# A change to a kernel

A Trainium2 kernel in raw Bass. Each change is traced through the code before it is run; then its result is given, and at the end why.

## The inputs

From the reference program:

~~~python
kernel_name = 'mk_conv_attn_hybrid_d4_conv_nchw128_r4_ca248a'
~~~

The reference program's inputs, by name, type and shape:

~~~text
x: float32 [16, 32, 16, 16]
L0_conv_A: float32 [16, 16]
L0_conv_Bm: float32 [16, 64]
L0_conv_Cm: float32 [64, 16]
L0_conv_D: float32 [64]
L0_conv_W_in: float32 [64, 32]
L0_conv_b_in: float32 [64]
L0_conv_W_out: float32 [32, 64]
L0_conv_b_out: float32 [32]
L0_conv_gamma: float32 [32]
L0_conv_beta: float32 [32]
L1_conv_w1: float32 [16, 32]
L1_conv_b1: float32 [16]
L1_conv_a1: float32 []
L1_conv_w2: float32 [16, 32]
L1_conv_b2: float32 [16]
L1_conv_a2: float32 []
L1_conv_wa: float32 [32, 32]
L1_conv_ba: float32 [32]
L1_conv_aa: float32 []
L2_attn_wq: float32 [32, 32]
L2_attn_wk: float32 [32, 32]
L2_attn_wv: float32 [32, 32]
L2_attn_wo: float32 [32, 32]
L2_attn_lora_A_q: float32 [8, 32]
L2_attn_lora_B_q: float32 [32, 8]
L2_attn_lora_A_k: float32 [8, 32]
L2_attn_lora_B_k: float32 [32, 8]
L2_attn_lora_A_v: float32 [8, 32]
L2_attn_lora_B_v: float32 [32, 8]
L2_ffn_W: float32 [32, 32]
L2_ffn_V: float32 [32, 32]
L2_ffn_gamma: float32 [32]
L2_ffn_beta: float32 [32]
L3_attn_fwd_in_proj: float32 [32, 164]
L3_attn_fwd_conv_w: float32 [96, 4]
L3_attn_fwd_conv_b: float32 [96]
L3_attn_fwd_A_log: float32 [4]
L3_attn_fwd_dt_bias: float32 [4]
L3_attn_fwd_D: float32 [4]
L3_attn_fwd_norm_w: float32 [64]
L3_attn_fwd_out_proj: float32 [64, 32]
L3_attn_bwd_in_proj: float32 [32, 164]
L3_attn_bwd_conv_w: float32 [96, 4]
L3_attn_bwd_conv_b: float32 [96]
L3_attn_bwd_A_log: float32 [4]
L3_attn_bwd_dt_bias: float32 [4]
L3_attn_bwd_D: float32 [4]
L3_attn_bwd_norm_w: float32 [64]
L3_attn_bwd_out_proj: float32 [64, 32]
L3_ffn_ffn_w1: float32 [33, 19, 32, 128]
L3_ffn_ffn_b1: float32 [33, 19, 128]
L3_ffn_ffn_w2: float32 [33, 19, 128, 32]
L3_ffn_ffn_b2: float32 [33, 19, 32]
L3_ffn_wq: float32 [33, 19, 32, 32]
L3_ffn_wk: float32 [33, 19, 32, 32]
L3_ffn_wv: float32 [33, 19, 32, 32]
L3_ffn_wo: float32 [33, 19, 32, 32]
L3_ffn_attn_mask: bool [33, 19]
L3_ffn_ffn_mask: bool [33, 19]
~~~

## The kernel

This version passes the check below. Parts that the changes do not touch are left out, as marked.

~~~python
from contextlib import ExitStack
import numpy as np
import concourse.bass as bass
from concourse import mybir
ALU = mybir.AluOpType
ACT = mybir.ActivationFunctionType
F32 = mybir.dt.float32
BF16 = mybir.dt.bfloat16
U32 = mybir.dt.uint32
I32 = mybir.dt.int32
AX = mybir.AxisListType.X
P = 128
B, C, T = 16, 32, 256
G = P // C
J = B // G
N = J * T
HALF = N // 2
TT = T // P
HEADS = 4
HD = C // HEADS
E2 = 2 * C
NS = 16
PH = E2 // HEADS
K = 4
NB, NOPS, HID = 33, 19, 128
ARENA = 29696
STATES = B * (T + 1)
BANKS = 8
STEP_BANK = HALF // B
assert BANKS * STEP_BANK == T
UNITS = 3 * B
STEPS = (4, 3, 3)
assert np.prod(STEPS) >= NB
EPS = 1e-5
MASKED = -1e30
ROWS = 2 * G * HEADS
WEIGHTS = [
    ("ident", P), ("centre", P), ("avg_by_group", G), ("block", P), ("eps", 1), ("one", 1),
    ("L0_W_in", P), ("L0_BmT", P), ("L0_AT", P), ("L0_Cm", P), ("L0_W_outT", P),
    ("L0_D", 1), ("L0_b_in", 1), ("L0_W_inT", E2), ("L0_beta", 1), ("L0_gamma", 1), ("L0_b_out", 1),
    ("L1_w1T", P), ("L1_w2T", P), ("L1_waT", P),
    ("L1_b1", 1), ("L1_b2", 1), ("L1_ba", 1), ("L1_a1", 1), ("L1_a2", 1), ("L1_aa", 1),
    ("neg_ident", P), ("ones32", C), ("group_mask", G),
    ("L2_wqT", P), ("L2_wkT", P), ("L2_wvT", P),
    ("L2_A_q", P), ("L2_A_k", P), ("L2_A_v", P), ("L2_B_qT", P), ("L2_B_kT", P), ("L2_B_vT", P),
    ("cos", T), ("sin", T), ("head_mask", G * HEADS), ("L2_wo_by_head", C),
    ("F_WT", P), ("F_VT", P), ("F_gamma", 1), ("F_beta", 1), ("avg_g", P),
    ("M_dtW", 2 * ROWS), ("M_dt_bias", 1), ("M_A_log", 1), ("M_sign", 1),
    ("key_rows", G), ("query_ones", G), ("query_rows", HEADS), ("key_minus_ones", HEADS), ("avg_e", 2 * C),
]
for _d in ("fwd", "bwd"):
    WEIGHTS += [(f"{_d}_proj", E2 + 2 * NS), (f"{_d}_taps", E2 + 2 * NS), (f"{_d}_z", 2 * P), (f"{_d}_bx", 1),
                (f"{_d}_bB", 1), (f"{_d}_bC", 1), (f"{_d}_D", 1), (f"{_d}_norm", 1), (f"{_d}_out", 2 * C)]
COL = {}
NW = 0
for _n, _w in WEIGHTS:
    COL[_n] = (NW, _w)
    NW += _w
CONSTS = [("identb", P), ("zeros", P), ("mask_above", P), ("mask_below", P), ("zeros2", P)]
CCOL = {}
NC = 0
for _n, _w in CONSTS:
    CCOL[_n] = (NC, _w)
    NC += _w
def hybrid_block(nc, x, weights, consts, w1, b1, w2, b2, wq, wk, wv, wo, attn_mask, ffn_mask, out):
    with ExitStack() as ctx:
        def sb(name, shape, dt=F32):
            return ctx.enter_context(nc.sbuf_tensor(name, shape, dt))
        class Signals(dict):
            def __missing__(self, what):
                self[what] = ctx.enter_context(nc.semaphore("s_" + what.replace(" ", "_")))
                return self[what]
        s = Signals()
        class Chain:
            def __init__(self, eng, sem):
                self.eng, self.sem, self.n = eng, sem, 0
            def __call__(self, ins):
                self.n += 1
                ins.then_inc(self.sem, 1)
                self.eng.wait_ge(self.sem, self.n)
        ps = ctx.enter_context(nc.psum_tensor("ps", [P, 8, HALF], F32))
        wsb = sb("wsb", [P, NW])
        csb = sb("csb", [P, NC], BF16)
        def W(name, rows=P):
            at, w = COL[name]
            return wsb[0:rows, at:at + w]
        def CB(name, rows=P):
            at, w = CCOL[name]
            return csb[0:rows, at:at + w]
        def CB_pair(first, second):
            assert CCOL[first][0] + CCOL[first][1] == CCOL[second][0]
            return csb[:, CCOL[first][0]:CCOL[second][0] + CCOL[second][1]]
        def banks(a, b):
            return ps[:, a:b, :].rearrange("p a b -> p (a b)")
        X = sb("X", [P, N])
        xc = sb("xc", [P, N])
        sq = sb("sq", [P, N])
        sigma = sb("sigma", [P, J * TT * G])
        xn = sb("xn", [P, N])
        u_w = sb("u_w", [P, P])
        g1 = sb("g1", [P, P])
        g2 = sb("g2", [P, P])
        d_wout = sb("d_wout", [E2, P])
        z_b = sb("z_b", [E2, 1])
        u_b = sb("u_b", [P, 1])
        o_b = sb("o_b", [P, 1])
        bn6 = sb("bn6", [P, J, 6])
        mv = sb("mv", [P, J, 2])
        rstd = sb("rstd", [P, J])
        prob = sb("prob", [P, 2, 3 * HALF])
        prob6 = prob[:].rearrange("p a (b c) -> p (a b) c", c=HALF)
        oat = sb("oat", [P, N])
        lora = sb("lora", [P, 3, P])
        den = sb("den", [P, N])
        vt = sb("vt", [P, J * TT, P])
        arena = sb("arena", [P, ARENA])
        states = arena[:, ARENA - STATES:].rearrange("p (g j t) -> p g j t", g=G, j=J)
        class Arena:
            def __init__(self):
                self.at = 0
            def __call__(self, *dims):
                n = int(np.prod(dims))
                v = arena[:, self.at:self.at + n]
                self.at += n
                assert self.at <= ARENA - STATES
                names = " ".join("abcd"[:len(dims)])
                if len(dims) == 1:
                    return v
                return v.rearrange(f"p ({names}) -> p {names}", **dict(zip("abcd", dims)))
        at = Arena()
        pr = at(3, N)
        pm = at(3, N)
        e2z = at(G, J, T)
        by_query1 = at(3, HALF)
        softmax1 = at(3, 4, TT)
        at = Arena()
        wqkv = sb("wqkv", [P, 3, P])
        wrot = sb("wrot", [P, 2, P])
        qk = at(2, N)
        qrs = at(N)
        kz = at(G * HEADS, J, T)
        by_query = at(3, HALF)
        softmax = at(3, 4, HEADS)
        nm = sb("nm", [P, 2, P], BF16)
        fst = sb("fst", [P, 8])
        at = Arena()
        xs = at(J, G, T + K - 1)
        wx = at(2, E2)
        wbc = at(2, 2, C)
        wout = at(2, 2 * C)
        xf = at(J, 2 * T)
        xdt = at(J * TT, G, HEADS, 2 * PH)
        bp = at(N)
        cp = at(N)
        bz = at(G, J, T)
        drow = bz.rearrange("p a b c -> p a (b c)")
        dtt = at(J * TT, 2 * ROWS)
        zf = at(J, 2 * T)
        yg = at(J, 2 * T)
        decay = at(3, HALF)
        gram = at(3, HALF)
        cs = at(J, T + 1)
        c3 = sb("c3", [P, J, T + 1], BF16)
        by_token = sb("by_token", [P, HEADS * N], BF16)
        low = lambda t: t.bitcast(BF16).rearrange("p (a n) -> p a n", n=N)
        key_side = ((low(xc[:]), low(sq[:])), (low(den[:]), low(vt[:].rearrange("p a b -> p (a b)"))))
        prob_flat = prob[:].rearrange("p a b -> p (a b)")
        query_side = (by_token[:].rearrange("p (h n) -> p h n", h=HEADS), low(prob_flat[:, 0:2 * N]))
        projected = prob_flat[:, 2 * N:3 * N]
        xr = x.rearrange("(j g) c h w -> (g c) j (h w)", g=G)
        Xj = X[:].rearrange("p (j t) -> p j t", j=J)
        def halves(t):
            return [t[:, h * HALF:(h + 1) * HALF] for h in range(2)]
        def norm_tensor(pe, n):
            for h in range(2):
                pe.wait_ge(s["X ready"], n + 1)
                nc.tensor.matmul(ps[:, h, :], W("centre"), halves(X)[h], start=True, stop=True).then_inc(s["centred"], 1)
            for h in range(2):
                pe.wait_ge(s["squares"], 2 * n + h + 1)
                for jt in range(h * 4, h * 4 + 4):
                    mm = nc.tensor.matmul(ps[:, 6 + h, jt * G:(jt + 1) * G], sq[:, jt * P:(jt + 1) * P], W("avg_by_group"),
                                          start=True, stop=True)
                mm.then_inc(s["variance"], 1)
            for h in range(2):
                pe.wait_ge(s["1/sigma"], 2 * n + h + 1)
                for jt in range(h * 4, h * 4 + 4):
                    mm = nc.tensor.matmul(ps[:, 2 + h, (jt % 4) * P:(jt % 4 + 1) * P],
                                          sq[:, jt * P:(jt + 1) * P], W("ident"),
                                          start=True, stop=True)
                mm.then_inc(s["1/sigma rows"], 1)
        def norm_vector(dve, n):
            for h in range(2):
                dve.wait_ge(s["squares"], 2 * n + h + 1)
                nc.vector.tensor_copy(halves(xc)[h], ps[:, h, :]).then_inc(s["centred copy"], 1)
            for h in range(2):
                dve.wait_ge(s["sigma"], 2 * n + h + 1)
                cols = sigma[:, h * 4 * G:(h + 1) * 4 * G]
                nc.vector.reciprocal(cols, cols).then_inc(s["1/sigma by token"], 1)
                dve.wait_ge(s["1/sigma by token"], 2 * n + h + 1)
                nc.vector.tensor_copy(halves(sq)[h].rearrange("p (a c) -> p a c", c=C),
                                      cols.unsqueeze(2).to_broadcast([P, 4 * G, C])).then_inc(s["1/sigma"], 1)
            for h in range(2):
                dve.wait_ge(s["1/sigma rows"], 2 * n + h + 1)
                dve.wait_ge(s["centred copy"], 2 * n + h + 1)
                nc.vector.tensor_tensor(halves(xn)[h], halves(xc)[h], ps[:, 2 + h, :], ALU.mult).then_inc(s["normalised"], 1)
        def norm_scalar(act, n):
            act.preload_act_table(ACT.Sqrt)
            for h in range(2):
                act.wait_ge(s["centred"], 2 * n + h + 1)
                nc.scalar.activation(halves(sq)[h], ps[:, h, :], ACT.Square).then_inc(s["squares"], 1)
            for h in range(2):
                act.wait_ge(s["variance"], 2 * n + h + 1)
                cols = slice(h * 4 * G, (h + 1) * 4 * G)
                nc.scalar.activation(sigma[:, cols], ps[:, 6 + h, cols], ACT.Sqrt, bias=W("eps")).then_inc(s["sigma"], 1)
        xnj = xn[:].rearrange("p (j t) -> p j t", j=J)
        def bank_fill(n, k, g, rows, w_in):
            mm = nc.tensor.matmul(ps[0:rows, k, g * P:(g + 1) * P], w_in[:, C * g:C * g + rows],
                                  xnj[:, :, STEP_BANK * k:STEP_BANK * (k + 1)], start=(g == 0), stop=True, skip_group_check=True)
            if g == G - 1:
                mm.then_inc(s["bank filled"], 1)
        def bank_out(k, g, rows, w_out):
            mm = nc.tensor.matmul(ps[C * g:C * g + C, k, 0:P], w_out, states[0:rows, g, :, STEP_BANK * k + 1:STEP_BANK * (k + 1) + 1],
                                  start=True, stop=True)
            if g == G - 1:
                mm.then_inc(s["bank out"], 1)
        def step_columns(k, rows, t):
            return ps[0:rows, k, :].rearrange("p (b t) -> p b t", t=STEP_BANK)[:, :, t]
        def recur_tensor(pe, n, rows, w_in, w_state, w_out):
            for t in range(T):
                k, r = t // STEP_BANK, t % STEP_BANK
                if r == 0 and n == 0:
                    pe.wait_ge(s["bank biased"], k + 1)
                if t > 0:
                    pe.wait_ge(s["state"], n * T + t)
                nc.tensor.matmul(step_columns(k, rows, r), w_state, states[0:rows, :, :, t].rearrange("p g j -> p (g j)"),
                                 start=False, stop=True, skip_group_check=True).then_inc(s["pre-state"], 1)
                if k > 0 and r in (4, 7, 10, 13):
                    bank_out(k - 1, (r - 4) // 3, rows, w_out)
                if k < BANKS - 1 and r in (17, 20, 23, 26):
                    if n == 0 and k + 1 == 6 and r == 17:
                        pe.wait_ge(s["L0 skip added"], 2)
                    if n == 1 and STEP_BANK * (k + 1) == P and r == 17:
                        pe.wait_ge(s["F input"], 2)
                    bank_fill(n, k + 1, (r - 17) // 3, rows, w_in)
            pe.wait_ge(s["state"], (n + 1) * T)
            for g in range(G):
                bank_out(BANKS - 1, g, rows, w_out)
        def recur_scalar(act, n, rows, func):
            for t in range(T):
                act.wait_ge(s["pre-state"], n * T + t + 1)
                nc.scalar.activation(states[0:rows, :, :, t + 1].rearrange("p g j -> p (g j)"),
                                     step_columns(t // STEP_BANK, rows, t % STEP_BANK), func).then_inc(s["state"], 1)
        def add_bank_out(dve, n, k):
            dve.wait_ge(s["bank out"], BANKS * n + k + 1)
            cols = Xj[:, :, STEP_BANK * k:STEP_BANK * (k + 1)]
            return nc.vector.tensor_tensor(cols, cols, ps[:, k, 0:P].rearrange("p (j t) -> p j t", j=J), ALU.add)
        def gate(dve, link, d, j):
            dve.wait_ge(s["M products"], 3 * B * d + 12 * (j + 1))
            link(nc.vector.scalar_tensor_tensor(yg[:, j, :], xf[:, j, :], W(("fwd", "bwd")[d] + "_D"), ps[:, 6 + j % 2, :],
                                                ALU.mult, ALU.add))
            dve.wait_ge(s["M z"], 4 * (d + 1))
            nc.vector.tensor_tensor(yg[:, j, :], yg[:, j, :], zf[:, j, :], ALU.mult).then_inc(s["M y"], 1)
        def decay_part(link, d, part):
            rows, dst = cs[ROWS * d:ROWS * (d + 1), :, :], c3[ROWS * part:ROWS * (part + 1), :, :]
            link(nc.vector.tensor_copy(dst, rows))
            if part < 2:
                link(nc.vector.tensor_tensor(rows, rows, dst, ALU.subtract))
        def decay_operand(d, k):
            sums = c3[:, :, 1 - d:1 - d + T]
            if k < G:
                return nc.vector.tensor_scalar(key_side[d][k // 2][:, k % 2, :].rearrange("p (j t) -> p j t", j=J), sums,
                                               W("key_rows")[:, k:k + 1], W("query_ones")[:, k:k + 1], ALU.mult, ALU.add)
            h = k - G
            return nc.vector.tensor_scalar(query_side[d][:, h, :].rearrange("p (j t) -> p j t", j=J), sums,
                                           W("query_rows")[:, h:h + 1], W("key_minus_ones")[:, h:h + 1], ALU.mult, ALU.add)
        at = Arena()
        w1z = at(G, HID)
        w1s = at(HID)
        w4 = at(4, C)
        wbd = at(4, P)
        hidden = at(2 * G, HALF)
        rq = at(2, N)
        rkz = at(G, J, T)
        rmb = at(J * TT * G)
        w2s = at(C)
        b1s = at(1)
        b2s = at(1)
        h0 = sb("h0", [C, C])
        best = sb("best", [1, 8])
        op_at = sb("op_at", [1, 8], U32)
        masks = sb("masks", [1, 2, NB * NOPS], I32)
        flags = prob[0:1].rearrange("p a b -> p (a b)")[:, 0:(NB + 1) * NOPS].rearrange("p (n o) -> p n o", n=NB + 1)
        skipped = sb("skipped", [1, NOPS])
        acting = sb("acting", [1, (NB + 1) * NOPS], I32)
        rnm = nm[0:J * TT * G]
        def routed(name, eng, attention, feed_forward, pick=None):
            count = [eng.alloc_register(f"n_{what}") for what in ("pick", "attention", "ffn")]
            for r in count:
                eng.reg_mov(r, 0)
            op, at, use_a, use_f = (eng.alloc_register(r) for r in ("op", "block", "attention_mask", "ffn_mask"))
            eng.wait_ge(s["op picked"], 1)
            eng.reg_load(op, op_at[0:1, 0:1])
            eng.reg_load(at, acting[0:1, bass.ds(nc.s_assert_within(eng.snap(op), 0, NOPS - 1), 1)])
            def step():
                i = nc.s_assert_within(eng.snap(at), 0, NB - 1)
                o = nc.s_assert_within(eng.snap(op), 0, NOPS - 1)
                at_op = nc.s_assert_within(i * NOPS + o, 0, NB * NOPS - 1)
                eng.reg_load(use_a, masks[0:1, 0, bass.ds(at_op, 1)])
                eng.reg_load(use_f, masks[0:1, 1, bass.ds(at_op, 1)])
                with eng.If_ne(use_a, 0):
                    attention(i, o, eng.snap(count[1]))
                    eng.reg_add(count[1], count[1], 1)
                eng.reg_add(count[0], count[0], 1)
                with eng.If_ne(use_f, 0):
                    feed_forward(i, o, eng.snap(count[2]), eng.snap(count[0]))
                    eng.reg_add(count[2], count[2], 1)
                if pick is not None:
                    with eng.If_eq(use_f, 0):
                        pick(eng.snap(count[0]))
                eng.wait_ge(s["op picked"], eng.snap(count[0]) + 1)
                eng.sem_inc(s[name + " saw the pick"], 1)
                eng.reg_load(op, op_at[0:1, 0:1])
                after = nc.s_assert_within(eng.snap(at) * NOPS + NOPS + eng.snap(op), 0, (NB + 1) * NOPS - 1)
                eng.reg_load(at, acting[0:1, bass.ds(after, 1)])
            outer, middle, inner = STEPS
            with eng.Fori(0, outer), eng.If_lt(at, NB), eng.Fori(0, middle), eng.If_lt(at, NB), eng.Fori(0, inner), eng.If_lt(at, NB):
                step()
        M_BLOCKS = (((0, 0), (0, 1), (1, 1)), ((0, 0), (1, 0), (1, 1)))
        block = ctx.enter_context(nc.Block())
        @block.sync
        def _(sp):
            sp.dma_start(Xj, xr).then_inc(s["x loaded"], 16)
            l0 = COL["L1_w1T"][0]
            sp.dma_start(wsb[:, 0:l0], weights[:, 0:l0]).then_inc(s["L0 weights loaded"], 16)
            sp.dma_start(wsb[:, l0:], weights[:, l0:]).then_inc(s["weights loaded"], 16)
            sp.dma_start(csb[:], consts).then_inc(s["consts loaded"], 16)
            sp.dma_start(masks[:, 0, :], attn_mask.rearrange("(a n) o -> a (n o)", a=1)).then_inc(s["masks loaded"], 16)
            sp.dma_start(masks[:, 1, :], ffn_mask.rearrange("(a n) o -> a (n o)", a=1)).then_inc(s["masks loaded"], 16)
            sp.wait_ge(s["M weights"], 1)
            sp.wait_ge(s["normalised"], 8)
            for i in range(K):
                for g in range(G):
                    sp.dma_start(xs[C * i:C * i + C, :, g, K - 1 - i:K - 1 - i + T],
                                 xn[C * g:C * g + C, :].rearrange("p (j t) -> p j t", j=J)).then_inc(s["M stack"], 16)
            sp.wait_ge(s["normalised"], 10)
            def attention(i, op, n):
                for m, w in enumerate((wq, wk, wv, wo)):
                    sp.dma_start(w4[:, m, :], w[bass.ds(i, 1), bass.ds(op, 1), :, :].rearrange("a b c d -> (a b) c d")
                                 .to_broadcast([G, C, C])).then_inc(s["R attention weights"], 16)
            def feed_forward(i, op, n, step):
                at = (bass.ds(i, 1), bass.ds(op, 1))
                sp.dma_start(w1s, w1[at[0], at[1], :, :].rearrange("a b c d -> (a b) c d").to_broadcast([G, C, HID]))\
                    .then_inc(s["R first weights"], 16)
                sp.wait_ge(s["R ffn written"], n * 2)
                sp.dma_start(b1s, b1[at[0], at[1], :].rearrange("a b (c d) -> (a b c) d", d=1)).then_inc(s["R ffn weights"], 16)
                sp.dma_start(w2s, w2[at[0], at[1], :, :].rearrange("a b c d -> (a b c) d")).then_inc(s["R ffn weights"], 16)
                sp.dma_start(b2s, b2[at[0], at[1], :].rearrange("a b (c d) -> (a b) c d", d=1).to_broadcast([G, C, 1]))\
                    .then_inc(s["R ffn weights"], 16)
            routed("sync", sp, attention, feed_forward)
            sp.wait_ge(s["X ready"], 6)
            sp.dma_start(out.rearrange("(j g) c h w -> (g c) j (h w)", g=G), Xj).then_inc(s["stored"], 16)
            sp.wait_ge(s["stored"], 16)
        @block.tensor
        def _(pe):
            pe.wait_ge(s["L0 weights loaded"], 16)
            nc.tensor.matmul(ps[:, 4, 0:P], W("L0_W_in", E2), W("L0_BmT", E2), start=True, stop=True)
            nc.tensor.matmul(ps[:, 4, P:2 * P], W("L0_Cm", E2), W("L0_W_outT", E2), start=True, stop=True)
            nc.tensor.matmul(ps[0:E2, 5, 0:1], W("L0_W_inT", C), W("L0_beta", C), start=True, stop=True).then_inc(s["L0 folds"], 1)
            pe.wait_ge(s["L0 z bias"], 1)
            nc.tensor.matmul(ps[:, 4, 2 * P:3 * P], W("L0_W_in", E2), d_wout[:], start=True, stop=True)
            nc.tensor.matmul(ps[:, 5, 2:3], W("L0_BmT", E2), z_b[:], start=True, stop=True)
            nc.tensor.matmul(ps[:, 5, 1:2], d_wout[:], z_b[:], start=True, stop=True).then_inc(s["L0 folds"], 1)
            norm_tensor(pe, 0)
            pe.wait_ge(s["L0 weights"], 1)
            pe.wait_ge(s["normalised"], 2)
            for g in range(G):
                bank_fill(0, 0, g, NS, u_w[:])
            for h in range(2):
                nc.tensor.matmul(ps[:, 6 + h, :], g2[:], halves(xn)[h], start=True, stop=True).then_inc(s["L0 skip"], 1)
            recur_tensor(pe, 0, NS, u_w[:], W("L0_AT", NS)[:, 0:NS], g1[0:NS, 0:C])
            pe.wait_ge(s["weights loaded"], 16)
            for i, w in enumerate("qkv"):
                mm = nc.tensor.matmul(ps[:, 0, i * P:(i + 1) * P], W("L2_A_" + w, HD), W(f"L2_B_{w}T", HD), start=True, stop=True)
            mm.then_inc(s["lora products"], 1)
            pe.wait_ge(s["gn done"], 1)
            for i, w in enumerate(("L1_w2T", "L1_w1T", "L1_waT")):
                for h in range(2):
                    nc.tensor.matmul(ps[:, 2 * i + h, :], W(w), halves(xn)[h], start=True, stop=True).then_inc(s["L1 proj"], 1)
            queries = pm[:, 1, :].rearrange("p (j t) -> p j t", j=J)
            pe.wait_ge(s["L1 prelu"], 2)
            for b in range(B + 4):
                if b < B:
                    j, g = b // G, b % G
                    if b < G:
                        pe.wait_ge(s["L1 keys"], b + 1)
                    if b >= 3:
                        pe.wait_ge(s["L1 exp"], b - 2)
                    for qt in range(TT):
                        mm = nc.tensor.matmul(ps[:, b % 3, qt * T:(qt + 1) * T], queries[:, j, qt * P:(qt + 1) * P], e2z[:, g, j, :],
                                              start=True, stop=True)
                    mm.then_inc(s["L1 scores"], 1)
                if b == 1:
                    pe.wait_ge(s["L1 prelu"], 3)
                    for jt in range(J * TT):
                        mm = nc.tensor.matmul(ps[:, 6 + jt // 4, (jt % 4) * P:(jt % 4 + 1) * P], pm[:, 2, jt * P:(jt + 1) * P],
                                              W("ident"), is_transpose=True, start=True, stop=True)
                    mm.then_inc(s["values turned"], 1)
                if 2 <= b < B + 2:
                    v = b - 2
                    pe.wait_ge(s["L1 probabilities"], v + 1)
                    if v >= 3:
                        pe.wait_ge(s["L1 turned saved"], v - 2)
                    for i in range(4):
                        mm = nc.tensor.matmul(ps[:, 3 + v % 3, i * P:(i + 1) * P], by_query1[:, v % 3, i * P:(i + 1) * P],
                                              W("ident"), is_transpose=True, start=True, stop=True)
                    mm.then_inc(s["L1 turned"], 1)
                if b >= 7 and b % G == 3:
                    j = (b - 7) // G
                    pe.wait_ge(s["L1 turned saved"], G * (j + 1))
                    pe.wait_ge(s["values by token"], 1)
                    for qt in range(TT):
                        c0 = (j % 2) * T + qt * P
                        for kt in range(TT):
                            for g in range(G):
                                mm = nc.tensor.matmul(ps[C * g:C * g + C, 6 + j // 2, c0:c0 + P], vt[:, j * TT + kt, C * g:C * g + C],
                                                      prob6[:, (j * G + g) % 6, (qt * TT + kt) * P:(qt * TT + kt + 1) * P],
                                                      start=(kt == 0), stop=(kt == TT - 1))
                    mm.then_inc(s["L1 pv"], 1)
            norm_tensor(pe, 1)
            pe.wait_ge(s["L2 weights"], 1)
            pe.wait_ge(s["normalised"], 4)
            for i, w in enumerate((wqkv[:, 1, :], wrot[:, 1, :], wqkv[:, 0, :], wrot[:, 0, :])):
                for h in range(2):
                    mm = nc.tensor.matmul(ps[:, 2 * i + h, :], w, halves(xn)[h], start=True, stop=True)
                mm.then_inc(s["L2 proj"], 1)
            pe.wait_ge(s["L2 rotated"], 1)
            for jt in range(J * TT):
                mm = nc.tensor.matmul(ps[:, jt // 4, (jt % 4) * P:(jt % 4 + 1) * P], xn[:, jt * P:(jt + 1) * P], wqkv[:, 2, :],
                                      start=True, stop=True)
            mm.then_inc(s["L2 proj"], 1)
            pe.wait_ge(s["consts loaded"], 16)
            pe.wait_ge(s["L2 values by token"], 1)
            pe.wait_ge(s["L2 rotated"], 2)
            q = qk[:, 0, :].rearrange("p (j t) -> p j t", j=J)
            for u in range(UNITS + 5):
                if u < UNITS:
                    b, part = u // 3, u % 3
                    j, g = b // G, b % G
                    if b < G and part == 0:
                        pe.wait_ge(s["L2 keys"] if g % 2 else s["L2 keys scalar"], g // 2 + 1)
                    if u >= 3:
                        pe.wait_ge(s["L2 exp"], u - 2)
                    bank = ps[:, part, :]
                    if part == 0:
                        nc.tensor.matmul(bank, CB("identb"), CB("mask_above").unsqueeze(1).to_broadcast([P, HEADS, P]),
                                         start=True, stop=False)
                        for h in range(HEADS):
                            mm = nc.tensor.matmul(bank[:, h * P:(h + 1) * P], q[:, j, 0:P], kz[:, g * HEADS + h, j, 0:P],
                                                  start=False, stop=(h == HEADS - 1))
                    else:
                        for h in range(2):
                            nc.tensor.matmul(bank[:, h * T:(h + 1) * T], q[:, j, P:T],
                                                  kz[:, g * HEADS + 2 * (part - 1) + h, j, :], start=(h == 0), stop=False)
                        mm = nc.tensor.matmul(bank.rearrange("p (h k) -> p h k", h=2)[:, :, P:T], CB("identb"),
                                              CB("mask_above").unsqueeze(1).to_broadcast([P, 2, P]), start=False, stop=True)
                    mm.then_inc(s["L2 scores"], 1)
                if u >= 2 and u - 2 < UNITS:
                    v = u - 2
                    pe.wait_ge(s["L2 probabilities"], v + 1)
# ... lines 470 to 474 left out
                    mm.then_inc(s["L2 turned"], 1)
                if u >= 5 and (u - 5) % 3 == 0 and (u - 5) // 3 < B:
                    b = (u - 5) // 3
                    j, g = b // G, b % G
                    pe.wait_ge(s["L2 turned saved"], 3 * (b + 1))
                    if b >= 2:
                        pe.wait_ge(s["L2 added"], b - 1)
                    for qt, kt in ((0, 0), (1, 0), (1, 1)):
                        for h in range(HEADS):
# ... lines 484 to 487 left out
                    mm.then_inc(s["L2 pv"], 1)
                if u >= 7 and (u - 7) % 3 == 0:
                    b = (u - 7) // 3
                    pe.wait_ge(s["L2 attended"], b + 1)
# ... lines 492 to 498 left out
            nc.tensor.matmul(ps[:, 6, 0:2], W("avg_g"), fst[:, 0:2], start=True, stop=True).then_inc(s["F stats"], 1)
            pe.wait_ge(s["F input"], 1)
            for g in range(G):
                bank_fill(1, 0, g, C, W("ident"))
# ... lines 503 to 508 left out
            def project_x(d):
                off = (K - 1) * d
                for gp in range(2):
                    for h in range(2):
                        for gl in range(2):
                            mm = nc.tensor.matmul(ps[E2 * gl:E2 * (gl + 1), 2 * gp + h, :], wx[:, d, :],
                                                  xs[:, 2 * h:2 * h + 2, 2 * gp + gl, off:off + T], start=True, stop=True)
                        mm.then_inc(s["M x proj"], 1)
            def project_z(d):
                for gp in range(2):
                    for h in range(2):
                        nc.tensor.matmul(ps[:, 2 * gp + h, :], W(("fwd", "bwd")[d] + "_z")[:, gp * P:(gp + 1) * P], halves(xn)[h],
                                         start=True, stop=True).then_inc(s["M z proj"], 1)
            def project_out(d):
                pe.wait_ge(s["M squares"], J * (d + 1))
                for bank, lhs, rhs, done in ((4, W("avg_e"), zf, s["M mean squares"]), (6, wout[:, d, :], yg, s["M out"])):
                    for h in range(2):
                        for gp in range(2):
                            mm = nc.tensor.matmul(ps[2 * C * gp:2 * C * (gp + 1), bank + h, :], lhs,
                                                  rhs[:, 2 * h:2 * h + 2, gp * T:(gp + 1) * T], start=True, stop=True)
                        mm.then_inc(done, 1)
# ... lines 530 to 539 left out
            for d in range(2):
# ... lines 541 to 572 left out
                for n in range(3 * B + 2):
                    if n < 3 * B:
# ... lines 575 to 579 left out
                        if n % 3 == 0:
# ... lines 581 to 584 left out
                            for i, (sk, tq) in enumerate(blocks):
                                mm = nc.tensor.matmul(ps[:, 4 + b % 2, i * P:(i + 1) * P], bz[:, g, j, sk * P:(sk + 1) * P],
                                                      cpj[:, j, tq * P:(tq + 1) * P], start=(i == 0), stop=(i == 2))
                            mm.then_inc(s["M CB"], 1)
                        diag = st_ == tt_
                        if diag:
                            nc.tensor.matmul(ps[:, n % 4, :], CB("identb"),
                                             CB("mask_below" if d == 0 else "mask_above").unsqueeze(1).to_broadcast([P, HEADS, P]),
                                             start=True, stop=False)
                        keys, queries = j * T + st_ * P, j * T + tt_ * P
                        nc.tensor.matmul(ps[:, n % 4, :], key_side[d][g // 2][:, g % 2, keys:keys + P],
                                         query_side[d][:, :, queries:queries + P], start=not diag, stop=True)\
                            .then_inc(s["M exponent"], 1)
                    if n >= 2:
# ... lines 599 to 602 left out
                        last = m % 3 == (d if tt_ == 0 else 2)
                        if m % 12 == 0 and 4 * d + j >= 2:
                            pe.wait_ge(s["M y"], 4 * d + j - 1)
                        pe.wait_ge(s["M gram"], 3 * B * d + m + 1)
                        c0 = (g // 2) * T + tt_ * P
                        y = [ps[E2 * (g % 2) + C * pair:E2 * (g % 2) + C * (pair + 1), 6 + j % 2, c0:c0 + P] for pair in range(2)]
                        for i in range(2):
                            for pair in range(2):
                                h = 2 * pair + i
                                mm = nc.tensor.matmul(y[pair], xdt[:, j * TT + st_, g, h, :], gram[:, m % 3, h * P:(h + 1) * P],
                                                      start=(first and i == 0), stop=(last and i == 1))
                        mm.then_inc(s["M products"], 1)
            project_out(1)
            norm_tensor(pe, 4)
            def attention(i, op, n):
# ... lines 618 to 642 left out
                for b in range(B + 1):
                    if b < B:
# ... lines 645 to 647 left out
                        for kt in range(TT):
                            nc.tensor.matmul(ps[:, b % 4, kt * T:(kt + 1) * T], rkz[:, g, j, kt * P:(kt + 1) * P], q[:, j, :],
                                             start=(kt == 0), stop=False)
                            for qt in range(TT):
                                row = (j * TT + qt) * G + g
                                for part in range(2):
                                    c0 = kt * T + qt * P
                                    mm = nc.tensor.matmul(ps[:, b % 4, c0:c0 + P],
                                                          CB("identb", rows)[:, row:row + 1].to_broadcast([rows, P]),
                                                          rnm[:, part, :], start=False, stop=(kt == 1 and qt == 1 and part == 1))
                        mm.then_inc(s["R scores T"], 1)
                    if b >= 1:
# ... lines 660 to 693 left out
        def _(act):
# ... lines 695 to 724 left out
            def keys_scalar(g):
                for h in range(HEADS):
                    gh = g * HEADS + h
                    ins = nc.scalar.activation(kz[:, gh, :, :].rearrange("p j t -> p (j t)"), qk[:, 1, :], ACT.Copy,
                                               scale=W("head_mask")[:, gh:gh + 1])
                ins.then_inc(s["L2 keys scalar"], 1)
# ... lines 731 to 767 left out
            def gates(d):
                for k in range(4):
                    gp, h = k // 2, k % 2
                    act.wait_ge(s["M z proj"], 4 * d + k + 1)
                    nc.scalar.activation(zf[:, 2 * h:2 * h + 2, gp * T:(gp + 1) * T],
                                         ps[:, k, :].rearrange("p (j t) -> p j t", j=2), ACT.Silu).then_inc(s["M z"], 1)
            def sigmas(d):
                for h in range(2):
                    act.wait_ge(s["M mean squares"], 2 * d + h + 1)
                    nc.scalar.activation(halves(oat)[h], halves(oat)[h] if d == 0 else ps[:, 4 + h, :], ACT.Sqrt, bias=W("eps"))\
                        .then_inc(s["M sigma"], 1)
            def squares(d, j):
                act.wait_ge(s["M y"], J * d + j + 1)
                nc.scalar.activation(zf[:, j, :], yg[:, j, :], ACT.Square).then_inc(s["M squares"], 1)
            gates(0)
            for d in range(2):
# ... lines 784 to 806 left out
                for n in range(3 * B):
# ... lines 808 to 811 left out
                    nc.scalar.activation(decay[:, n % 3, :], ps[:, n % 4, :], ACT.Exp).then_inc(s["M decay"], 1)
                    if n % 12 == 6 and n > 12:
                        squares(d, n // 12 - 1)
                    if d == 1 and n == 2:
                        act.wait_ge(s["M mean squares saved"], 2)
                        sigmas(0)
                        act.preload_act_table(ACT.Exp)
                squares(d, J - 1)
                act.preload_act_table(ACT.Silu if d == 0 else ACT.Sqrt)
            act.wait_ge(s["M forward added"], 1)
            sigmas(1)
            norm_scalar(act, 4)
            def attention(i, op, n):
                for m, dst in enumerate((rq[:, 0, :], rq[:, 1, :], oat[:])):
                    act.wait_ge(s["R proj"], n * 3 + (m + 1))
                    nc.scalar.activation(dst, banks(2 * m, 2 * m + 2), ACT.Copy).then_inc(s["R copied"], 1)
                act.wait_ge(s["R values turned"], n + 1)
                nc.scalar.activation(vt[:].rearrange("p a b -> p (a b)"), banks(6, 8), ACT.Copy).then_inc(s["R values by token"], 1)
                for b in range(B):
                    act.wait_ge(s["R scores T"], n * B + (b + 1))
                    if b >= 2:
                        act.wait_ge(s["R pv"], n * B + (b - 1))
                    nc.scalar.activation(prob[:, b % 2, 0:HALF], ps[:, b % 4, :], ACT.Exp, scale=C ** -0.5).then_inc(s["R exp"], 1)
            def feed_forward(i, op, n, step):
                act.preload_act_table(ACT.Relu)
                act.wait_ge(s["R ffn weights"], n * 48 + 48)
                for k in range(0, 2 * G, 2):
                    act.wait_ge(s["R hidden"], n * 8 + (k + 1))
                    nc.scalar.activation(hidden[:, k, :], ps[:, k % 4, :], ACT.Relu, bias=b1s).then_inc(s["R relu scalar"], 1)
            routed("scalar", act, attention, feed_forward)
        @block.vector
        def _(dve):
            link = Chain(dve, s["vector step"])
            dve.wait_ge(s["x loaded"], 16)
            nc.vector.memset(states[:, :, :, 0:1], 0.0).then_inc(s["X ready"], 1)
            dve.wait_ge(s["L0 weights loaded"], 16)
            nc.vector.tensor_scalar(d_wout[:], W("L0_W_outT", E2), W("L0_D", E2), None, ALU.mult).then_inc(s["L0 d_wout"], 1)
            dve.wait_ge(s["L0 folds"], 1)
            nc.vector.tensor_tensor(z_b[:], W("L0_b_in", E2), ps[0:E2, 5, 0:1], ALU.add).then_inc(s["L0 d_wout"], 1)
            dve.wait_ge(s["L0 d_wout"], 2)
            nc.vector.scalar_tensor_tensor(u_w[:], ps[:, 4, 0:P], W("L0_gamma"), W("block"), ALU.mult, ALU.mult)
            nc.vector.tensor_tensor(g1[:], W("block"), ps[:, 4, P:2 * P], ALU.mult).then_inc(s["L0 z bias"], 1)
            dve.wait_ge(s["L0 folds"], 2)
            nc.vector.scalar_tensor_tensor(g2[:], ps[:, 4, 2 * P:3 * P], W("L0_gamma"), W("block"), ALU.mult, ALU.mult)
            nc.vector.tensor_copy(u_b[:], ps[:, 5, 2:3])
            nc.vector.tensor_tensor(o_b[:], W("L0_b_out"), ps[:, 5, 1:2], ALU.add).then_inc(s["L0 weights"], 1)
            norm_vector(dve, 0)
            def bias_bank(k):
                dve.wait_ge(s["bank filled"], k + 1)
                nc.vector.tensor_scalar(ps[0:NS, k, :], ps[0:NS, k, :], u_b[0:NS], None, ALU.add).then_inc(s["bank biased"], 1)
            bias_bank(0)
            for h in range(2):
                dve.wait_ge(s["L0 skip"], h + 1)
                nc.vector.scalar_tensor_tensor(halves(X)[h], ps[:, 6 + h, :], o_b[:], halves(X)[h], ALU.add, ALU.add)\
                    .then_inc(s["L0 skip added"], 1)
            dve.wait_ge(s["L0 skip added"], 2)
            bias_bank(1)
            dve.wait_ge(s["masks loaded"], 32)
            either = flags.rearrange("p n o -> p (n o)")[:, 0:NB * NOPS]
            link(nc.vector.tensor_tensor(acting[:, 0:NB * NOPS], masks[:, 0, :], masks[:, 1, :], ALU.max))
# ... lines 872 to 876 left out
            link(nc.vector.tensor_copy(acting[:], flags.rearrange("p n o -> p (n o)")))
            for k in range(BANKS):
                if k > 0:
                    add_bank_out(dve, 0, k - 1)
                if 0 < k < BANKS - 1:
                    bias_bank(k + 1)
            link(add_bank_out(dve, 0, BANKS - 1))
            for j in range(J):
                ins = nc.vector.bn_stats(bn6[:, j, :], Xj[:, j, :])
# ... lines 886 to 907 left out
            def prelu(i, slope):
                dve.wait_ge(s["L1 biased"], i + 1)
                link(nc.vector.tensor_scalar(pm[:, i, :], pr[:, i, :], 0.0, W(slope), ALU.min, ALU.mult))
                nc.vector.scalar_tensor_tensor(pm[:, i, :], pr[:, i, :], 0.0, pm[:, i, :], ALU.max, ALU.add)\
                    .then_inc(s["L1 prelu"], 1)
# ... lines 913 to 949 left out
            def keys_vector(g):
                for h in range(HEADS):
                    gh = g * HEADS + h
                    ins = nc.vector.tensor_scalar(kz[:, gh, :, :].rearrange("p j t -> p (j t)"), qk[:, 1, :],
                                                  W("head_mask")[:, gh:gh + 1], None, ALU.mult)
                ins.then_inc(s["L2 keys"], 1)
            for u in range(UNITS + 6):
# ... lines 957 to 960 left out
                if u < UNITS:
# ... lines 962 to 966 left out
                    nc.vector.tensor_scalar(softmax[:, u % 3, 1, 0:heads], softmax[:, u % 3, 0, 0:heads], -HD ** -0.5, None, ALU.mult)\
                        .then_inc(s["L2 minus max"], 1)
                if u >= 1 and u - 1 < UNITS:
                    v = u - 1
                    heads = HEADS if v % 3 == 0 else 2
# ... lines 972 to 974 left out
                    nc.vector.tensor_tensor(rows, rows, softmax[:, v % 3, 3, 0:heads].unsqueeze(2)
                                            .to_broadcast([P, heads, HALF // heads]), ALU.mult).then_inc(s["L2 probabilities"], 1)
                if u >= 6 and (u - 6) % 3 == 0 and (u - 6) // 3 < B:
                    b = (u - 6) // 3
                    dve.wait_ge(s["L2 pv"], b + 1)
                    if b >= G:
                        dve.wait_ge(s["L2 out"], b - G + 1)
                    nc.vector.tensor_copy(oat[:, (b % G) * T:(b % G + 1) * T], ps[:, 6 + b % 2, 0:T]).then_inc(s["L2 attended"], 1)
                if u >= 8 and (u - 8) % 3 == 0:
                    b = (u - 8) // 3
                    dve.wait_ge(s["L2 out"], b + 1)
                    rows = X[C * (b % G):C * (b % G) + C, (b // G) * T:(b // G + 1) * T]
                    ins = nc.vector.tensor_tensor(rows, rows, ps[C * (b % G):C * (b % G) + C, 6 + b % 2, T:2 * T], ALU.add)
                    ins.then_inc(s["L2 added"] if b < B - 1 else s["X ready"], 1)
            norm_vector(dve, 2)
            for h in range(2):
# ... lines 991 to 1005 left out
            for tc in range(TT):
                cols = slice(tc * P, (tc + 1) * P)
                nc.vector.tensor_scalar(xn[:].rearrange("p (j t) -> p j t", j=J)[:, :, cols],
                                        banks(4, 6).rearrange("p (j t) -> p j t", j=J)[:, :, cols], fst[:, 5:6], fst[:, 6:7],
                                        ALU.mult, ALU.add).then_inc(s["F input"], 1)
            nc.vector.memset(wbc.rearrange("p a b c -> p (a b c)"), 0.0)
            nc.vector.memset(xs[:, :, :, 0:K - 1], 0.0)
# ... lines 1013 to 1020 left out
            ins.then_inc(s["M weights"], 1)
            for k in range(BANKS):
                ins = add_bank_out(dve, 1, k)
            ins.then_inc(s["X ready"], 1)
# ... lines 1025 to 1049 left out
            for d, name in enumerate(("fwd", "bwd")):
# ... lines 1051 to 1054 left out
                def times_dt(q):
                    dve.wait_ge(s["M x turned"], 4 * d + q + 1)
                    for i in range(2):
                        ins = nc.vector.tensor_tensor(
                            xdt[:, 2 * q:2 * q + 2].rearrange("p a g (q i) e -> p a (g q) (i e)", i=2)
                            [:, :, :, i * (C + PH):i * (C + PH) + PH],
                            ps[:, q, :].rearrange("p (a r e) -> p a r e", a=2, e=2 * PH)[:, :, :, i * PH:(i + 1) * PH],
                            dtt[:, 2 * q:2 * q + 2, :].rearrange("p a (r i) -> p a r i", i=2)
                            [:, :, d * ROWS // 2:d * ROWS // 2 + 2 * G, i:i + 1].to_broadcast([P, 2, 2 * G, PH]), ALU.mult)
                    return ins
                def split_b(g):
                    nc.vector.tensor_scalar(bz[:, g, :, :].rearrange("p j t -> p (j t)"), bp, W("group_mask")[:, g:g + 1],
                                            None, ALU.mult).then_inc(s["M B split"], 1)
# ... lines 1068 to 1073 left out
                for n in range(3 * B):
                    b, count = n // 3, 3 * B * d + n
                    dve.wait_ge(s["M CB"], B * d + b + 1)
                    dve.wait_ge(s["M decay"], count + 1)
                    if count >= 3:
# ... lines 1079 to 1085 left out
                    if n == 3:
                        split_b(3)
                    if n % 12 == 3 and n > 12:
                        gate(dve, link, d, n // 12 - 1)
                    if d == 0 and n in (6, 9, 12):
                        decay_part(link, 1, n // 3 - 2)
                    if d == 0 and 20 <= n < 20 + G + HEADS:
                        ins = decay_operand(1, n - 20)
                        if n == 20 + G + HEADS - 1:
                            ins.then_inc(s["M decay operands"], 1)
                    if d == 1 and n % 12 == 8:
                        dve.wait_ge(s["M sigma"], 2)
                        cols = slice((n // 12) * T, (n // 12 + 1) * T)
# ... lines 1099 to 1101 left out
                        if n == 44:
                            ins.then_inc(s["M forward added"], 1)
                gate(dve, link, d, J - 1)
            for h in range(2):
# ... lines 1106 to 1114 left out
            def pick(n):
                nc.vector.transpose(h0[:], xn[0:C, 0:C]).then_inc(picks, 1)
                dve.wait_ge(picks, n * 3 + 1)
                dve.sem_inc(s["vector pick step"], 1)
                nc.vector.max(best[:], h0[0:1, 0:NOPS]).then_inc(picks, 1)
                dve.wait_ge(picks, n * 3 + 2)
                dve.sem_inc(s["vector pick step"], 1)
                nc.vector.max_index(op_at[:], best[:], h0[0:1, 0:NOPS]).then_inc(picks, 1)
                dve.wait_ge(picks, n * 3 + 3)
                nc.vector.memset(h0[0:1, 0:1], 0.0).then_inc(s["op picked"], 1)
# ... lines 1125 to 1162 left out
                def out_half(h):
                    dve.wait_ge(s["R ffn out"], n * 8 + 4 * (h + 1))
                    nc.vector.tensor_scalar(halves(xn)[h], ps[:, 4 + h, :], b2s, None, ALU.add).then_inc(s["R ffn written"], 1)
# ... lines 1166 to 1178 left out
def _grouped(w):
    out = np.zeros((P, P), np.float32)
    for g in range(G):
        out[C * g:C * g + w.shape[0], C * g:C * g + w.shape[1]] = w
    return out
def _slots(v):
    out = np.zeros(v.shape[:-1] + (G, C), np.float32)
    out[..., :, :v.shape[-1]] = v[..., None, :]
    return out.reshape(v.shape[:-1] + (P,))
def _pack(a):
    w = np.zeros((P, NW), np.float32)
    def put(name, v):
        at, width = COL[name]
        v = np.asarray(v, np.float32)
        if v.ndim == 1:
            v = v[:, None]
        assert v.shape[1] == width, (name, v.shape)
        w[:v.shape[0], at:at + width] = v
# ... lines 1197 to 1202 left out
    put("avg_g", np.tile(np.eye(C), (G, G)) / G)
# ... lines 1204 to 1212 left out
    put("L0_W_in", np.tile(a["L0_conv_W_in"], (1, G)))
# ... lines 1214 to 1216 left out
    put("L0_W_outT", np.tile(a["L0_conv_W_out"].T, (1, G)))
# ... lines 1218 to 1221 left out
    put("L0_gamma", np.tile(a["L0_conv_gamma"], G))
    put("L0_b_out", np.tile(a["L0_conv_b_out"], G))
# ... lines 1224 to 1232 left out
    for n in "qkv":
        put(f"L2_A_{n}", np.tile(a["L2_attn_lora_A_" + n], (1, G)))
        put(f"L2_B_{n}T", np.tile(a["L2_attn_lora_B_" + n].T, (1, G)))
    freq = (1.0 / np.float32(10000.0) ** (np.arange(0, HD, 2, dtype=np.float32) / HD)).astype(np.float32)
    angle = np.arange(T, dtype=np.float32)[:, None] * freq[None, :]
    put("cos", np.tile(np.repeat(np.cos(angle), 2, axis=1).T, (P // HD, 1)))
    put("sin", np.tile(np.repeat(np.sin(angle), 2, axis=1).T, (P // HD, 1)))
    put("F_WT", _grouped(a["L2_ffn_W"].T))
    put("F_VT", _grouped(a["L2_ffn_V"].T))
    put("F_gamma", np.tile(a["L2_ffn_gamma"], G))
    put("F_beta", np.tile(a["L2_ffn_beta"], G))
    dtw, dtb, alog = (np.zeros(n + (2, 2, G, HEADS), np.float32) for n in ((P,), (), ()))
    for d, name in enumerate(("fwd", "bwd")):
        m = {k: a[f"L3_attn_{name}_{k}"] for k in ("in_proj", "conv_w", "conv_b", "A_log", "dt_bias", "D", "norm_w", "out_proj")}
        taps = m["conv_w"].T if d == 0 else m["conv_w"].T[::-1]
        put(name + "_proj", np.tile(m["in_proj"][:, E2:2 * E2 + 2 * NS], (K, 1)))
# ... lines 1249 to 1253 left out
        put(name + "_bx", np.tile(m["conv_b"][:E2], 2))
        put(name + "_bB", _slots(m["conv_b"][E2:E2 + NS]))
        put(name + "_bC", _slots(m["conv_b"][E2 + NS:]))
        put(name + "_D", np.tile(np.repeat(m["D"], PH), 2))
        put(name + "_norm", np.tile(m["norm_w"], 2))
# ... lines 1259 to 1268 left out
    use, group, head = (v.reshape(-1) for v in np.meshgrid(range(2), range(G), range(HEADS), indexing="ij"))
    of_group, of_head = group[:, None] == np.arange(G), head[:, None] == np.arange(HEADS)
    for name, v in (("key_rows", of_group * use[:, None]), ("query_ones", of_group * (1 - use[:, None])),
                    ("query_rows", of_head * (1 - use[:, None])), ("key_minus_ones", -1 * of_head * use[:, None])):
        put(name, np.tile(v, (3, 1)))
    put("avg_e", np.repeat(np.repeat(np.eye(2), E2, axis=0), C, axis=1) / E2)
    return w
def _pack_consts(dtype):
    c = np.zeros((P, NC), np.float32)
    def put(name, v):
        at, width = CCOL[name]
        c[:v.shape[0], at:at + width] = v
    r = np.arange(P)
    put("identb", np.eye(P))
    put("mask_above", np.where(r[None, :] > r[:, None], MASKED, 0))
    put("mask_below", np.where(r[None, :] < r[:, None], MASKED, 0))
    return c.astype(dtype)
def _words(mask):
    padded = np.zeros(mask.shape + (4,), np.uint8)
    padded[..., 0] = mask.view(np.uint8)
    return padded.view(np.int32)[..., 0]
def kernel(**inputs):
# ... lines 1291 to 1294 left out
    arrays = {
        "x": np.ascontiguousarray(a["x"]),
        "weights": _pack(a),
        "consts": _pack_consts(mybir.dt.np(BF16)),
        "w1": a["L3_ffn_ffn_w1"], "b1": a["L3_ffn_ffn_b1"], "w2": a["L3_ffn_ffn_w2"], "b2": a["L3_ffn_ffn_b2"],
        "wq": a["L3_ffn_wq"], "wk": a["L3_ffn_wk"], "wv": a["L3_ffn_wv"], "wo": a["L3_ffn_wo"],
# ... lines 1301 to 1303 left out
    args = {k: nc.dram_tensor(k, v.shape, mybir.dt.from_np(v.dtype), kind="ExternalInput").ap() for k, v in arrays.items()}
    args["out"] = nc.dram_tensor("out", (B, C, 16, 16), F32, kind="ExternalOutput").ap()
# ... lines 1306 to 1308 left out
~~~

## The check

Each version is built for the chip and then run in the instruction-level simulator with its race detector on. The run must end, and the outputs must be finite and agree with the reference within bounds. A version can fail by a data race, a semaphore race, a deadlock, NaN or inf, wrong values, a read of memory that it has not written, or a refusal by the build. The simulator fills memory that was never written with NaN and refuses most reads of bytes that still belong to an earlier tile. The race detector takes semaphore waits and drains, with what follows from them, as order. Queue order serves between TensorE's matmuls and transposes, except in the row-tile case below; on another engine it does not order a compute instruction's write after an earlier compute instruction's read, whatever the distance. It also counts as data races, when nothing orders them, two engines on one PSUM bank and 32-partition quadrant, reads included; two matmuls from different row tiles of one tiling mode into one bank and quadrant; and two Pool instructions in which different Q7 cores both read or both write the same 16 partitions, the cores being counted from each operand's start partition. A wait on an engine's compute instruction covers its earlier compute instructions. Most reads of SBUF or PSUM bytes last written under another tensor's name are refused, padding included.

## Change 1, to the kernel above

~~~diff
--- before.py
+++ after.py
@@ -31,6 +31,8 @@
 UNITS = 3 * B
 STEPS = (4, 3, 3)
 assert np.prod(STEPS) >= NB
+SPARE_ROWS, SPARE_COLS = P, P
+SPARE_NOT_AT = (4, 7, 10, 13, 17, 20, 23, 26)
 EPS = 1e-5
 MASKED = -1e30
 ROWS = 2 * G * HEADS
@@ -225,22 +227,29 @@
                 mm.then_inc(s["bank out"], 1)
         def step_columns(k, rows, t):
             return ps[0:rows, k, :].rearrange("p (b t) -> p b t", t=STEP_BANK)[:, :, t]
+        def spare_matmul(k):
+            nc.tensor.matmul(ps[0:SPARE_ROWS, (k + 2) % BANKS, 0:SPARE_COLS], CB("identb")[:, 0:SPARE_ROWS],
+                             CB_pair("mask_above", "mask_below")[:, 0:SPARE_COLS], start=True, stop=True)
         def recur_tensor(pe, n, rows, w_in, w_state, w_out):
             for t in range(T):
                 k, r = t // STEP_BANK, t % STEP_BANK
+                if n == 0 and t == 0:
+                    pe.wait_ge(s["consts loaded"], 16)
+                if n == 0 and k == 4 and r == 0:
+                    pe.wait_ge(s["L0 skip added"], 2)
+                if n == 1 and k == 2 and r == 0:
+                    pe.wait_ge(s["F input"], 2)
                 if r == 0 and n == 0:
                     pe.wait_ge(s["bank biased"], k + 1)
                 if t > 0:
                     pe.wait_ge(s["state"], n * T + t)
                 nc.tensor.matmul(step_columns(k, rows, r), w_state, states[0:rows, :, :, t].rearrange("p g j -> p (g j)"),
                                  start=False, stop=True, skip_group_check=True).then_inc(s["pre-state"], 1)
+                if t % STEP_BANK not in SPARE_NOT_AT:
+                    spare_matmul(k)
                 if k > 0 and r in (4, 7, 10, 13):
                     bank_out(k - 1, (r - 4) // 3, rows, w_out)
                 if k < BANKS - 1 and r in (17, 20, 23, 26):
-                    if n == 0 and k + 1 == 6 and r == 17:
-                        pe.wait_ge(s["L0 skip added"], 2)
-                    if n == 1 and STEP_BANK * (k + 1) == P and r == 17:
-                        pe.wait_ge(s["F input"], 2)
                     bank_fill(n, k + 1, (r - 17) // 3, rows, w_in)
             pe.wait_ge(s["state"], (n + 1) * T)
             for g in range(G):
~~~

### Trace

1. The diff, hunk by hunk.
   - Constants: `SPARE_ROWS, SPARE_COLS = P, P` gives 128 and 128; `SPARE_NOT_AT` lists eight values of r.
   - `spare_matmul(k)`: new TensorE write to `ps[0:128, (k + 2) % 8, 0:128]` with `start=True`, reading `csb` columns of `identb` and `mask_above`.
   - `recur_tensor`, top of the step: a new wait on `consts loaded` at n=0, t=0; `L0 skip added` >= 2 moves to n=0, k=4, r=0; `F input` >= 2 moves to n=1, k=2, r=0.
   - `recur_tensor`, after the state matmul: `spare_matmul(k)` at 24 of the 32 values of r.
   - The two old waits before `bank_fill` go.

2. Constants. `STEP_BANK = HALF // B` = 512 // 16 = 32, so r runs over 0..31 and k over 0..7. The excluded r values are those of `bank_out` (4, 7, 10, 13) and `bank_fill` (17, 20, 23, 26). Spares run at r = 0, 1, 2, 3, 5 and so on to 31, for n=0 and n=1 alike.

3. Operands. `CB("identb")[:, 0:128]` and the first 128 columns of `CB_pair("mask_above", "mask_below")` are both BF16 in SBUF with 128 partitions. The adjacency assert holds, because `CONSTS` puts `mask_below` straight after `mask_above`. The output is 128 fp32 columns, 512 bytes, inside one 2 KiB bank. Is `csb` written before the first read? `sp.dma_start(csb[:], consts).then_inc(s["consts loaded"], 16)` writes it whole, and the new wait at n=0, t=0 precedes the first spare. The products are -1e30 or 0, both finite. Legal and initialised.

4. Do the spares spoil accumulation bits? By the Trainium skill's PSUM page, a `first_mm` matmul clears the bits of its whole bank on the quadrants it writes. During k=0 the spare hits bank 2, while recurrence adds go to bank 0 and fills to bank 1. Bank 2 is filled during k=1, when the spare is on bank 3. That fill begins with `start=(g == 0)`, which clears quadrant 0 again, and g=1..3 then overwrite their own columns. All 512 columns of rows 0..15 (n=0) or 0..31 (n=1) are refreshed. The -1e30 left in the other partitions of column range 0:128 is replaced by `bank_out`, which writes all four quadrants with `start=True` before the vector reads. At k=6 and k=7 the targets are banks 0 and 1, whose recurrence is over. Values are not spoilt by this route, provided any reader of banks 0 and 1 is finished; that goes to steps 7 and 8.

5. First trips, n=0. At k=0 the spare enters bank 2, last read by VectorE in `norm_vector(dve, 0)`. `pe.wait_ge(s["normalised"], 2)` orders that. Bank 3 at k=1 is the same. Banks 4 and 5 at k=2 and 3 held the folds; the vector reads them before `L0 weights`, which PE awaits before `recur_tensor`. Bank 6 at k=4 was read by `halves(X)[h], ps[:, 6 + h, :]`; the moved wait `L0 skip added` >= 2 at k=4, r=0 stands before the first spare there, and bank 7 at k=5 follows it. The scalar variance reads of banks 6 and 7 precede `normalised`. Closed.

6. Could a moved wait deadlock? `L0 skip added` reaches 2 from vector work needing only `L0 skip`, already issued by PE before the recurrence. `F input` reaches 2 from the loop over `tc`, which stands ahead of the vector's `add_bank_out(dve, 1, k)`, so it does not need n=1 bank outputs. Moving both earlier is safe, and the later fills remain covered.

7. Last trips, n=0. At k=6 the spare writes bank 0. Its pending reader is `add_bank_out(dve, 0, 0)`, which reads `ps[:, 0, 0:P]`. On the vector queue this runs at loop k=1, followed by `bias_bank(2)`, whose increment takes `bank biased` to 3. PE waits `bank biased` >= 7 at k=6, and a wait on an engine's compute instruction covers its earlier compute instructions. So the read of bank 0 is ordered. At k=7 the target is bank 1; `add_bank_out(dve, 0, 1)` precedes `bias_bank(3)`, and PE has waited for 8. Closed by `if r == 0 and n == 0: pe.wait_ge(s["bank biased"], k + 1)`. That guard names n == 0, so the question returns for n=1.

8. Last trips, n=1. There `bank_out(0, ...)` runs during k=1 at r = 4, 7, 10, 13 and writes `ps[C * g:C * g + C, 0, 0:P]`; at g=3 `bank out` becomes 9. The vector then runs `for k in range(BANKS): ins = add_bank_out(dve, 1, k)`, whose first trip waits for `bank out` >= 9 and reads `ps[:, 0, 0:P]`. At k=6, r=0 (t=192) PE issues the spare into `ps[0:128, 0, 0:128]`: the very same bytes, all four quadrants.
   What does PE await between? For n=1 the `bank biased` wait is skipped; `F input` >= 2 at k=2 comes from instructions ahead of the adds in vector program order, so it covers none of them. The remaining wait is `s["state"]` >= 256 + t, raised by ScalarE in `recur_scalar`, whose only wait is `pre-state`, raised by PE. No vector instruction after `F input` is in that chain. `X ready` is raised only after the eighth add, and nothing in `recur_tensor` waits on it.

9. Could the distance help? About 180 recurrence steps separate the output from the spare, but distance is timing and not an order, and the vector also has the `wbc` and `xs` memsets and further work ahead of the adds. The PSUM page says to guard by bank and quadrant with semaphores, and that hardware does not arbitrate. At k=7 the same holds for bank 1 against `add_bank_out(dve, 1, 1)`. Before the change, PE did not return to banks 0 and 1 within the n=1 recurrence.

10. Remaining n=1 targets. Banks 2 and 3 at k=0 and 1 were read in `norm_vector(dve, 2)`, ahead of `F input`. Banks 4 and 5, read by the two `F input` instructions, are guarded by the moved wait at k=2. Lines 991 to 1005 and 503 to 508 are left out, but they cannot place a wait inside the printed loop.
    Row tiles: the spare uses all 128 rows, so it is not a second row tile in one tiling mode with the K=16 or K=32 matmuls, and these go to other banks at the time.

11. Weighing. Operands, initialisation, bits, the n=0 pass and the moved waits hold. The n=1 wraparound does not: a PE write to banks 0 and 1 is unordered with VectorE's read of the same bytes, on every schedule. If the timing went wrong, `X` would also receive mask values, but the missing order is met first. The forecast is a data race in PSUM during the second recurrence, at k=6.

Verdict before the run: it fails with a data race (chance of passing: 4 in 100).

### Result

The version failed with a data race.

~~~text
PsumBankConflict: PSUM bank conflict (core 0): PE WRITE(ps) and the earlier DVE READ(ps) both use PSUM bank 0, partitions 0-31, and nothing orders them: the earlier instruction is DVE instruction #483 and engine PE is only synchronized with DVE instructions through #471.
Prior Instruction I-7700 : DVE TensorTensor wait:S[s_bank_out]>=9 out=[dt.float32@X_set:[[1024, 128], [256, 4], [1, 32]]] in=[dt.float32@X_set:[[1024, 128], [256, 4], [1, 32]], dt.float32@ps_set:[[4096, 128], [1, 128]]] op=AluOpType.add 
Current Instruction I-2724 :  PE Matmult out=[dt.float32@ps_set:[[4096, 128], [1, 128]]] in=[dt.bfloat16@csb_set+256:[[640, 128], [1, 128]], dt.bfloat16@csb_set:[[640, 128], [1, 128]]] start_tensor_calc=True stop_tensor_calc=True tile_size=(128, 128) tile_position=(0, 0) 
~~~

## Trying a fix

Step 8 found this: the DVE read #483 (I-7700, `s_bank_out` >= 9) is the first n=1 add, and PE's I-2724 is the k=6 spare, synchronized only through #471. A repair that leaves the spares where they are must order the adds of banks 0 and 1 before the k=6 and k=7 spares.

~~~diff
--- before.py
+++ after.py
@@ -238,4 +238,6 @@
                 if n == 0 and k == 4 and r == 0:
                     pe.wait_ge(s["L0 skip added"], 2)
+                if n == 1 and k >= BANKS - 2 and r == 0:
+                    pe.wait_ge(s["spare bank read"], k - BANKS + 3)
                 if n == 1 and k == 2 and r == 0:
                     pe.wait_ge(s["F input"], 2)
@@ -1031,4 +1033,6 @@
             for k in range(BANKS):
                 ins = add_bank_out(dve, 1, k)
+                if k < 2:
+                    ins.then_inc(s["spare bank read"], 1)
             ins.then_inc(s["X ready"], 1)
             norm_vector(dve, 3)
~~~

The adds of banks 0 and 1 raise the count to 1 and 2, and PE awaits those counts at k=6 and k=7. Their inputs are issued by k=1 and k=2, so no cycle is visible. The eighth add keeps its single `X ready` increment. The risks are one more semaphore and a left-out vector instruction before the adds that might await later PE work; that is unlikely, since `norm_tensor` awaits `X ready` from those adds. Chance of passing: 91 in 100.

The patched version passed the check.

The patched version passes, which confirms that the missing order was the fault and that no cycle arises; it was not run on a chip. The patch cures the fault and keeps every spare. It gives up PE's freedom to run ahead of VectorE's first two adds at k = 6 and k = 7 of n = 1. The forecast guessed at left-out lines ahead of the adds. The wait for bank 1 was not tested alone.

## Why change 1 failed

The deciding rule is that two engines on one bank and quadrant need an order between them. It stands in the check and on the Trainium skill's PSUM page. Before the change, PE did not write banks 0 and 1 again inside the n = 1 recurrence after their `bank_out`, and `X ready` ordered the later writes.

That page says the hardware does not arbitrate, so a chip is exposed: a late add would meet a collision or read mask values. Actual overlap is not run.

The trace in hindsight. The forecast was right. Step 8 decided it: the n = 1 spare at t = 192 against the first add, with no wait in between that covers the add.

Step 9 is false in "About 180 recurrence steps": `bank_out(0, ...)` ends at k = 1, r = 13, t = 45, and 192 - 45 = 147. Step 6 is false in "needing only `L0 skip`": `bias_bank(0)` stands ahead on the vector queue and waits for `bank filled` >= 1, which PE also issued before the recurrence, so the conclusion holds.

Step 10 rested partly on left-out lines. The result confirms bank 0 in n = 1. Bank 1 at k = 7, the second place named, was not reached in the failing version; the patched version orders it with its own count and passes.

To carry over. When filler matmuls are added to a loop with a modulo bank index, check the wrapped banks in every call of the loop against the pending reads and writes of the other engines, especially where a wait is conditional on the call, as `n == 0` is here.
